# A change to a kernel

A Trainium2 kernel in raw Bass. Each change is traced through the code before it is run; then its result is given, and at the end why.

## The inputs

From the reference program:

~~~python
kernel_name = 'mk_flamingo_gated_d4_seqx_r8_a0c88b'
~~~

The reference program's inputs, by name, type and shape:

~~~text
x: float32 [8, 256, 128]
ctx_1024: float32 [8, 256, 128]
g_xattn: float32 [4]
g_ffn: float32 [4]
L0_xattn_random_features: float32 [8, 32]
L0_ffn_W_qkv: float32 [128, 384]
L0_ffn_b_qkv: float32 [384]
L0_ffn_W_gate: float32 [128, 8]
L0_ffn_b_gate: float32 [8]
L0_ffn_W_experts: float32 [8, 128, 128]
L0_ffn_b_experts: float32 [8, 128]
L1_xattn_Wq: float32 [128, 512]
L1_xattn_Wkv: float32 [128, 1024]
L1_xattn_Wout: float32 [512, 128]
L1_xattn_bout: float32 [128]
L1_ffn_w_router: float32 [128, 8]
L1_ffn_fc1_w: float32 [8, 128, 256]
L1_ffn_fc2_w: float32 [8, 128, 128]
L1_ffn_gate_w: float32 [128, 256]
L1_ffn_up_w: float32 [128, 256]
L1_ffn_down_w: float32 [256, 128]
L2_xattn_Wq: float32 [128, 128]
L2_xattn_bq: float32 [128]
L2_xattn_Wk: float32 [128, 128]
L2_xattn_bk: float32 [128]
L2_xattn_Wv: float32 [128, 128]
L2_xattn_bv: float32 [128]
L2_xattn_Wo: float32 [128, 128]
L2_xattn_bo: float32 [128]
L2_ffn_shared_w1: float32 [128, 512]
L2_ffn_shared_b1: float32 [512]
L2_ffn_shared_w2: float32 [512, 128]
L2_ffn_shared_b2: float32 [128]
L2_ffn_router_w: float32 [128, 8]
L2_ffn_router_b: float32 [8]
L2_ffn_exp_w1: float32 [8, 128, 512]
L2_ffn_exp_b1: float32 [8, 512]
L2_ffn_exp_w2: float32 [8, 512, 128]
L2_ffn_exp_b2: float32 [8, 128]
L3_xattn_Wq: float32 [128, 128]
L3_xattn_bq: float32 [128]
L3_xattn_Wk: float32 [128, 128]
L3_xattn_bk: float32 [128]
L3_xattn_Wv: float32 [128, 128]
L3_xattn_bv: float32 [128]
L3_xattn_Wo: float32 [128, 128]
L3_xattn_bo: float32 [128]
L3_ffn_sim_matrix: float32 [128, 16]
L3_ffn_gates: float32 [16]
L3_ffn_q_proj: float32 [16, 128, 128]
L3_ffn_k_proj: float32 [16, 128, 128]
L3_ffn_v_proj: float32 [16, 128, 128]
L3_ffn_o_proj: float32 [16, 128, 128]
~~~

## The kernel

This version passes the check below. Parts that the changes do not touch are left out, as marked.

~~~python
from contextlib import ExitStack
import numpy as np
import concourse.bass as bass
from concourse import mybir
F32, BF16 = mybir.dt.float32, mybir.dt.bfloat16
ACT = mybir.ActivationFunctionType
ALU = mybir.AluOpType
AX = mybir.AxisListType
NB, T, D = 8, 256, 128
P = 128
NT = T // P
H, HD = 16, 8
PAD = 32
HG = P // PAD
NG = H // HG
M_RF = 32
H1, HD1 = 8, 64
E8, E16 = 8, 16
PARTS = 3
# ... lines 20 to 26 stand in the diff
PACK3 = [("router1", E8), ("fc1", E8 * 2 * D), ("fc2", E8 * D), ("gate_w", 2 * D), ("up_w", 2 * D), ("down_w", 2 * D),
         ("wq2", D), ("wk2", D), ("wv2", 128), ("wo2", 128),
# ... lines 29 to 61 left out
    return sum(n for _, n in pack)
class Counter:
    def __init__(self, sem):
        self.sem, self.total = sem, 0
class Signal:
    def __init__(self, counter, steps):
        self.counter, self.base = counter, counter.total
        counter.total += steps
    def at(self, n):
        return self.counter.sem, self.base + n
    def one(self):
        return self.counter.sem, 1
    def landed(self):
        return self.counter.sem, 16
class Chain:
    def __init__(self, signal):
        self.done, self.n = signal, 0
# ... lines 79 to 87 left out
class Shared:
    def __init__(self, nc, ctx):
        self.nc, self.ctx = nc, ctx
        self.sems, self.bufs, self.w = {}, {}, {}
        self.block_ctx, self.first, self.last, self.lasting = ExitStack(), None, None, -1
        self.psum = [ctx.enter_context(nc.psum_tensor(f"bank{i}", [P, 512], F32)) for i in range(8)]
    def sb(self, name, shape, dtype=F32):
        if name not in self.bufs:
            self.bufs[name] = self.ctx.enter_context(self.nc.sbuf_tensor(name, shape, dtype))
        return self.bufs[name]
# ... lines 98 to 101 left out
        return self.nc.tensor.transpose(out, tile, self.w["ident"])
    def lasting_sem(self, name):
        sem = self.ctx.enter_context(self.nc.semaphore(name))
        self.lasting = max(self.lasting, sem.num)
        return sem
    def sem(self, name, steps):
        if name not in self.sems:
            sem = self.block_ctx.enter_context(self.nc.semaphore(name))
            self.first = sem.num if self.first is None else min(self.first, sem.num)
            self.last = sem.num if self.last is None else max(self.last, sem.num)
            self.sems[name] = Counter(sem)
        return Signal(self.sems[name], steps)
    def end_block(self):
        assert self.first > self.lasting
        self.nc.all_engine_barrier(sems_to_clear=range(self.first, self.last + 1))
        self.block_ctx.close()
        self.sems, self.first, self.last = {}, None, None
class Workspace:
    def __init__(self, k, side):
        self.whole = k.sb(f"work{side}", [P, 4 * NG, T])
        self.kT, self.qT, self.oT, self.extra = (self.whole[:, i * NG:(i + 1) * NG, :] for i in range(4))
        self.work = self.extra.rearrange("p (u j) t -> p u j t", j=NT)
# ... lines 124 to 139 stand in the diff
        self.o = self.oT.rearrange("p (j c) t -> p j (c t)", j=NT)
        self.work = k.sb("top_work", [P, 2, NT, T])
        self.p, self.pT = k.sb("top_p", [P, 2, NT, T])[:, :, :, :], k.sb("top_pT", [P, 2, NT, T])[:, :, :, :]
class Units:
    def units(self, first, count, rounds, tail, closing):
        self.first, self.count, self.rounds = first, count, rounds
# ... lines 146 to 149 left out
    def at(self, s, lag, r):
        u, rest = divmod(s - self.first - r, self.rounds)
        return u - lag if s >= self.first and rest == 0 and 0 <= u - lag < self.count else -1
# ... lines 153 to 157 left out
        self.ring = 1 if self.banks[0] is self.banks[1] else 2
        self.work, self.rest = buf.work, k.sb("top_rest", [P, NT, T])
# ... lines 160 to 238 left out
    def __init__(self, k, side, tag, x, bank):
        self.k, self.x, self.bank = k, x, bank
        self.y, self.yT = k.sb(f"y{side}", [P, NT, D]), k.sb(f"yT{side}", [P, T])
        self.stats, self.mv = k.sb(f"ln_stats{side}", [P, NT, 6]), k.sb(f"ln_mv{side}", [P, NT, 2])
        self.var, self.rstd = k.sb(f"ln_var{side}", [P, NT]), k.sb(f"ln_rstd{side}", [P, NT])
        n = f"ln{side}{tag}_"
        self.chain = Chain(k.sem(n + "dve", 4))
        self.var_ready, self.rstd_ready = k.sem(n + "var_ready", 1), k.sem(n + "rstd_ready", 1)
        self.y_ready, self.turned, self.yT_ready = k.sem(n + "y_ready", 2), k.sem(n + "turned", 2), k.sem(n + "yT_ready", 1)
# ... lines 248 to 257 left out
    def dve_scale(self, dve, before=None):
# ... lines 259 to 276 left out
    RING = 4
    def __init__(self, k, side, x, ctxT, ctx_tok, banks, load, start=None):
        self.name = "performer"
        self.k, self.x, self.ctxT, self.ctx_tok, self.banks, self.load, self.start = k, x, ctxT, ctx_tok, banks, load, start
# ... lines 281 to 283 left out
        self.qf, self.kf, self.q1 = work.qT, work.kT, work.extra
# ... lines 285 to 287 left out
        self.oT = work.oT
# ... lines 289 to 293 left out
        self.q1_ready = k.sem(n + "q1", 16)
        self.a_ps, self.a_copied, self.a_masked = k.sem(n + "a_ps", 16), k.sem(n + "a_copied", 16), k.sem(n + "a_masked", 8)
        self.pv_done, self.oT_copied, self.back = k.sem(n + "pv", 8), k.sem(n + "oT", 4), k.sem(n + "back", 8)
# ... lines 297 to 313 left out
                nc.tensor.matmul(out[g], w["hsum"][:, g * P:(g + 1) * P], self.ksq, start=False,
                                 stop=True).then_inc(*self.proj_ready.one())
# ... lines 316 to 409 left out
            nc.gpsimd.tensor_tensor(v, v, self.k.w["tri"].unsqueeze(1).unsqueeze(1).broadcast_to([P, 2, 2, P]),
                                    ALU.mult).then_inc(*self.a_masked.one())
# ... lines 412 to 444 left out
class HeadsStart(Units):
    def __init__(self, k, side, layer, x, ctxT, banks, tops, before):
        self.name = f"start{layer}"
        self.k, self.x, self.ctxT, self.banks, self.layer, self.tops, self.before = k, x, ctxT, banks, layer, tops, before
# ... lines 449 to 454 stand in the diff
    def pe(self, pe, s):
        nc, w, b, L = self.k.nc, self.k.w, self.banks, self.layer
        if s == 0:
            self.before.wait_banks(pe)
            nc.tensor.matmul(b[2][:, 0:T], w[f"wk{L}"], self.ctxT[:, :], start=True, stop=True).then_inc(*self.proj.one())
# ... lines 460 to 466 left out
        if s == 2:
            pe.wait_ge(*self.ln.yT_ready.at(1))
            nc.tensor.matmul(b[1][:, 0:T], w[f"wq{L}"], self.ln.yT[:, :], start=True, stop=True).then_inc(*self.proj.one())
    def act(self, act, s):
# ... lines 471 to 477 stand in the diff
        if s == 1:
# ... lines 479 to 485 stand in the diff
        if s == 0:
            v = self.tops.heads_v
            self.k.nc.gpsimd.memset(v[:, :, :, HD:HD + 1], 1.0).then_inc(*self.padded.one())
# ... lines 489 to 494 stand in the diff
        if s == 1:
            self.ln.dve_scale(dve)
class HeadsTop(TopSelect):
    def __init__(self, k, layer, banks, tops, topk, before, previous=None, start=None):
        self.name = f"heads{layer}"
        self.previous, self.start = previous, start
        self.k, self.banks, self.topk, self.tops, self.before = k, banks, topk, tops, before
        buf = TopSpace(k)
        self.v, self.p, self.oT = tops.heads_v, buf.p, buf.oT
        self.pT = [buf.pT[:, u, :, :] for u in range(2)] + tops.pT3
        self.nmax = k.sb("top_nmax", [P, H, NT])
# ... lines 506 to 524 stand in the diff
            for u in range(self.ring):
                self.score(pe, u)
        u = self.at(s, 0, 2) + self.ring
        if self.ring <= u < H:
# ... lines 529 to 543 left out
    def pe_pv(self, pe, u):
        g = u // HG
        pe.wait_ge(*self.pT_copied.at(u + HG))
        if g >= 2:
            pe.wait_ge(*self.oT_copied.at(g - 1))
        elif u == 0 and self.previous is not None:
            pe.wait_ge(*self.previous.o_ready.at(self.previous.count))
        for kt in range(NT):
            for i in range(HG):
                mm = self.k.nc.tensor.matmul(self.banks[3][PAD * i:PAD * (i + 1), (g % 2) * T:(g % 2 + 1) * T],
# ... lines 554 to 566 stand in the diff
        u = self.at(s, 2, 0)
        if u >= 0 and u % HG == HG - 1:
            g = u // HG
            act.wait_ge(*self.pv_done.at(g + 1))
            if g == 0 and self.before is not None:
                act.wait_ge(*self.before.back.at(NT))
            self.k.nc.scalar.activation(self.oT[:, g, :], self.banks[3][:, (g % 2) * T:(g % 2 + 1) * T],
# ... lines 574 to 599 stand in the diff
            if u >= 0:
                yield from self.select(dve, u, r)
class HeadsEnd(Units):
    def __init__(self, k, side, layer, x, bank, gate, tops=None, gated=None):
        self.name = f"end{layer}"
        self.tops, self.gated = tops, gated
        self.k, self.x, self.bank, self.layer, self.gate = k, x, bank, layer, gate
        self.oT = TopSpace(k).oT
        self.o, self.otT = k.sb(f"y{side}", [P, NT, D]), k.sb(f"yT{side}", [P, T])
        self.rden = k.sb("top_rden", [P, NT, H])
        n = "end_"
        self.chain = Chain(k.sem(n + "dve", 3))
        self.back, self.o_ready, self.o_turned = k.sem(n + "back", 2), k.sem(n + "o", 2), k.sem(n + "o_turned", 1)
        self.otT_ready, self.out_ps = k.sem(n + "otT", 1), k.sem(n + "out", 1)
        self.units(5, 0, 1, 0, 0)
    def cuts(self, s):
        return 1 if s < NT or s == 4 else 0
    def pe(self, pe, s):
        nc, w, b, L = self.k.nc, self.k.w, self.bank, self.layer
# ... lines 619 to 662 left out
class PlainHeads(Units):
    RING = 4
    def __init__(self, k, side, layer, x, ctxT, banks, tag, gate=None, router=None, before=None, start=None, gated=None):
        self.name = f"heads{layer}"
        self.gated = gated
        self.k, self.x, self.banks, self.layer, self.gate = k, x, banks, layer, gate
        self.before, self.start = before, start
        self.order = "kqv" if ctxT is None else "kvq"
        self.ln = LayerNorm(k, side, tag, x, banks[0])
# ... lines 672 to 678 stand in the diff
        self.rden, self.o = k.sb(f"att_rden{side}", [P, NT, H]), self.ln.y
        self.otT = self.ln.yT
        n = f"att{side}_"
        self.chain = Chain(k.sem(n + "dve", 2 if gate is None else 3))
        self.proj, self.proj_copied = k.sem(n + "proj", 3), k.sem(n + "proj_copied", 3)
        self.scores, self.max_ready, self.exp_done = k.sem(n + "scores", 16), k.sem(n + "max", 16), k.sem(n + "exp", 16)
# ... lines 685 to 691 stand in the diff
        if u == 0:
# ... lines 693 to 704 stand in the diff
        return early if s == 0 else self.order[len(early):] if s == 2 else ""
    def project(self, pe, what):
        nc, w, b, L = self.k.nc, self.k.w, self.banks, self.layer
        if what == "k":
# ... lines 709 to 722 left out
    def pe(self, pe, s):
        nc, w, b, L = self.k.nc, self.k.w, self.banks, self.layer
# ... lines 725 to 732 left out
        for what in self.projected(s):
# ... lines 734 to 801 left out
    def act(self, act, s):
        nc, b, L = self.k.nc, self.banks, self.layer
        if s == 1:
            self.ln.act(act)
        for what in self.projected(s):
            act.wait_ge(*self.proj.at(self.order.index(what) + 1))
            if what == "v":
# ... lines 809 to 822 stand in the diff
            if u >= 2:
                act.wait_ge(*self.pT_ps.at(u - 1))
            for j in range(NT):
                e = nc.scalar.activation(self.p[:, u % 2, j, :], b[u % 2][:, j * T:(j + 1) * T], ACT.Exp,
                                         bias=self.nmax[:, u, j:j + 1])
            e.then_inc(*self.exp_done.one())
        u = self.at(s, 2, 0)
        if u >= 0:
            act.wait_ge(*self.pT_ps.at(u + 1))
            if u >= 4:
                act.wait_ge(*self.pv_done.at(u // HG))
            nc.scalar.activation(self.pT[u % 4], b[2][:, :].rearrange("p (k t) -> p k t", k=NT), ACT.Copy).then_inc(*self.pT_copied.one())
        u = self.at(s, 3, 0)
        if u >= 0 and u % HG == HG - 1:
            g = u // HG
            act.wait_ge(*self.pv_done.at(g + 1))
            nc.scalar.activation(self.oT[:, g, :], b[3][:, (g % 2) * T:(g % 2 + 1) * T], ACT.Copy).then_inc(*self.oT_copied.one())
# ... lines 840 to 860 stand in the diff
            if self.gated is not None:
                dve.wait_ge(*self.gated.chain.done.at(1))
# ... lines 863 to 885 left out
    def __init__(self, k, side, x, ctxT, banks, tops, before, weights=None, wide=None):
        self.name = "start1"
        self.wide = wide
        self.k, self.x, self.ctxT, self.banks, self.tops, self.before, self.weights = k, x, ctxT, banks, tops, before, weights
        self.ln = LayerNorm(k, side, "d", x, banks[0])
        n = "start_"
        self.proj, self.proj_copied, self.padded = k.sem(n + "proj", 10), k.sem(n + "proj_copied", 6), k.sem(n + "padded", 1)
        self.units(3, 0, 1, 0, 0)
# ... lines 894 to 951 left out
    def __init__(self, k, banks, tops, before, previous=None, start=None):
        self.name = "wide"
        self.previous, self.start = previous, start
        self.k, self.banks, self.tops, self.before = k, banks, tops, before
        buf = TopSpace(k)
# ... lines 957 to 960 left out
        self.scores, self.max_ready, self.exp_done = k.sem(n + "scores", 8), k.sem(n + "max", 8), k.sem(n + "exp", 8)
        self.p_ready, self.pT_ps, self.pT_copied = k.sem(n + "p", 8), k.sem(n + "pT_ps", 8), k.sem(n + "pT", 8)
        self.pv_done, self.rden_ready, self.o_ready = k.sem(n + "pv", 8), k.sem(n + "rden", 8), k.sem(n + "o", 8)
# ... lines 964 to 1041 left out
    def __init__(self, k, side, x, banks, gate):
        self.name = "end1"
        self.k, self.x, self.banks, self.gate = k, x, banks, gate
        self.o = TopSpace(k).o
        self.otT = Workspace(k, side).kT.rearrange("p (j a) (b t) -> p j (a b) t", j=NT, t=P)
        n = "end_"
        self.chain = Chain(k.sem(n + "dve", 1))
        self.back, self.otT_ready, self.out_ps = k.sem(n + "back", 2), k.sem(n + "otT", 2), k.sem(n + "out", 1)
        self.units(3, 0, 1, 0, 0)
# ... lines 1051 to 1083 left out
    def __init__(self, k, side, x, bank, gate, rest, tops=None, mix=None):
        self.name = "end1"
        self.tops, self.mix = tops, mix
        self.k, self.x, self.bank, self.gate = k, x, bank, gate
        self.o, self.otT = TopSpace(k).o, rest.rearrange("p (j a) (b t) -> p j (a b) t", j=NT, t=P)
        n = "end_"
        self.chain = Chain(k.sem(n + "dve", 1))
        self.back, self.otT_ready, self.out_ps = k.sem(n + "back", 2), k.sem(n + "otT", 2), k.sem(n + "out", 1)
        self.units(4, 0, 1, 0, 0)
# ... lines 1093 to 1128 left out
    def __init__(self, k, side, tag, kind, lhsT, weight, bias, bank, t_bank=None):
        self.k, self.kind, self.lhsT, self.weight, self.bias, self.bank, self.t_bank = k, kind, lhsT, weight, bias, bank, t_bank
        self.nmax, self.sum = k.sb(f"rt_nmax{side}", [P, NT]), k.sb(f"rt_sum{side}", [P, NT])
# ... lines 1132 to 1142 left out
        self.comb_ready = k.sem(n + "comb", 1)
# ... lines 1144 to 1204 left out
        comb, chosen = self.comb[:, :, 0:E8], self.wk[:, :, 0:E8]
# ... lines 1206 to 1225 left out
    def __init__(self, k, side, x, out, att, banks, gate, stored=None):
        self.name = "linear"
        self.stored = stored
        self.k, self.x, self.out, self.att, self.banks, self.gate = k, x, out, att, banks, gate
        self.yT, self.rt = att.ln.yT, att.rt
# ... lines 1231 to 1235 left out
        self.parts = E8 // self.PART
# ... lines 1237 to 1240 left out
        j, part = divmod(u, self.parts)
# ... lines 1242 to 1306 left out
class WeightedSum:
    def __init__(self, k, side, tag, comb, acc, part):
        self.k, self.comb, self.acc, self.part = k, comb, acc, part
        n = f"sum{side}{tag}_"
        self.taken, self.added = k.sem(n + "taken", 9), k.sem(n + "added", 8)
    def act_first(self, y):
        self.k.nc.scalar.activation(self.acc[:, :, :], y, ACT.Copy).then_inc(*self.taken.one())
    def act_expert(self, act, e, y):
        if e >= 2:
            act.wait_ge(*self.added.at(e - 1))
        for j in range(NT):
            ins = self.k.nc.scalar.activation(self.part[:, e % 2, j, :], y[:, j * D:(j + 1) * D], ACT.Copy,
                                              scale=self.comb[:, j, e:e + 1])
# ... lines 1320 to 1326 left out
class GatedExperts(Units):
    def __init__(self, k, side, x, banks, gate):
        self.name = "gated"
        self.k, self.x, self.banks, self.gate = k, x, banks, gate
        self.ln = LayerNorm(k, side, "a", x, banks[0])
# ... lines 1332 to 1338 stand in the diff
        self.hT_ready, self.y_ps = k.sem(n + "hT", 10), k.sem(n + "y_ps", 9)
        self.N = 2 + E8
        self.units(3, self.N, 1, 3, 1)
    def wait_banks(self, pe):
        pe.wait_ge(*self.hT_ready.at(self.N))
        pe.wait_ge(*self.sum.taken.at(E8 + 1))
# ... lines 1345 to 1436 left out
        self.k, self.x, self.bank, self.gate = k, x, bank, gate
        self.ln = LayerNorm(k, side, "a", x, bank)
        self.rt = Router(k, side, "a", "top", self.ln.yT, "router1", None, bank)
        self.th, self.hT = rest[:, 0, :], rest[:, 1:3, :]
        self.sum = WeightedSum(k, side, "a", self.rt.comb, rest[:, 3, :].rearrange("p (j d) -> p j d", j=NT),
                               rest[:, 4:6, :].rearrange("p e (j d) -> p e j d", j=NT))
# ... lines 1443 to 1543 left out
class GeluExperts(Units):
    SLOTS = 3
    def __init__(self, k, side, tag, x, banks, gate, w2_slots, slots_free=None):
# ... lines 1547 to 1550 left out
        self.k, self.x, self.banks, self.gate = k, x, banks, gate
        self.ln = LayerNorm(k, side, tag, x, banks[0])
# ... lines 1553 to 1559 stand in the diff
        self.N = 1 + E8
        self.units(3, self.N, 2, 4, 1)
    def wait_banks(self, pe):
        pe.wait_ge(*self.hT_ready.at(self.N * FF2))
        pe.wait_ge(*self.sum.taken.at(E8 + 1))
# ... lines 1565 to 1648 left out
    def sync(self, sp):
# ... lines 1650 to 1652 left out
        for u in range(self.N):
# ... lines 1654 to 1658 left out
            sp.dma_start(self.w2_slots[u % self.SLOTS], self.k.experts_dram[:, (self.N + u) * n:(self.N + u + 1) * n]).then_inc(*self.w2_in[u % self.SLOTS].landed())
class MixedAttention(Units):
    SUM = 6
    def __init__(self, k, side, x, batch, bank, gate):
        self.name = "mixed"
        self.k, self.x, self.batch, self.bank, self.gate = k, x, batch, bank, gate
# ... lines 1665 to 1667 left out
        self.m8, self.none, self.ngm = k.sb("mix_m8", [P, NT, 8]), k.sb("mix_none", [P, NT]), k.sb("mix_ngm", [P, NT])
# ... lines 1669 to 1676 stand in the diff
        n = "mix_"
# ... lines 1678 to 1680 left out
        self.turned, self.wT_ready, self.parts_ready = k.sem(n + "turned", 1), k.sem(n + "wT", 1), k.sem(n + "parts", 4)
        self.wb_ps, self.wb_ready, self.z_ready = k.sem(n + "wb_ps", 8), k.sem(n + "wb", 8), k.sem(n + "z", 8)
        self.qkv_ps, self.qkv_copied = k.sem(n + "qkv_ps", 2), k.sem(n + "qkv", 3)
        self.scores, self.max_ready, self.exp_done, self.p_ready = k.sem(n + "scores", 1), k.sem(n + "max", 1), k.sem(n + "exp", 2), k.sem(n + "p", 2)
        self.pT_ps, self.pT_copied, self.o_ps, self.o_copied = k.sem(n + "pT_ps", 1), k.sem(n + "pT", 1), k.sem(n + "o_ps", 1), k.sem(n + "o", 1)
        self.zo2_ready, self.out_ps, self.x_done = k.sem(n + "zo2", 8), k.sem(n + "out", 1), k.sem(n + "x_done", 2)
# ... lines 1687 to 1918 left out
    def __init__(self, *args):
        super().__init__(*args)
        self.zp_ready, self.zo_ready = self.k.sem("mix_zp", 2), self.k.sem("mix_zo", 6)
        self.home = [*self.k.psum[0:7], self.bank]
        self.v_bank, self.s_bank, self.t_bank = self.k.psum[4:7]
        self.steps = 13
# ... lines 1925 to 2070 left out
    def __init__(self, k, i, tops, weights=None, load_here=False, rest=None, mix=None, loads=None, wide=None):
        self.k, self.batch, b = k, i, k.psum[0:4]
        self.load_here = load_here
        x, self.ctxT, self.load = k.x[i % 3], k.ctxT[i % 3], k.sem("load", 48) if load_here else loads and loads.load
        att = PlainHeads(k, "P", 0, k.x_in, None, b, "b", router=("prob", "gate0", "bgate0"))
        self.linear = LinearExperts(k, "P", k.x_in, x, att, b, 4, mix and mix.stored)
        self.start = WideStart(k, "P", x, self.ctxT, b, tops, self.linear, weights, wide)
        self.stages = [Performer(k, "P", k.x_in, self.ctxT, k.ctx_tok, b, self.load, rest and rest.start), att, self.linear, self.start]
# ... lines 2079 to 2082 left out
    def __init__(self, k, i, first=None, rest=None):
        self.k, self.batch, self.load, self.first, self.rest = k, i, k.sem("load", 48), first, rest
# ... lines 2085 to 2098 left out
    def __init__(self, k, i, tops=None, gated=None):
        self.end = HeadsEnd(k, "M", 3, k.x[i % 3], k.psum[7], 3, tops, gated)
        kind = MixedAttentionInManyBanks if i == NB - 1 else MixedAttention
        self.mix = kind(k, "M", k.x[i % 3], i, k.psum[7], 7)
        self.stages = [self.end, self.mix]
# ... lines 2104 to 2106 left out
    def __init__(self, k, dram, weights_in):
        self.k, self.dram, self.weights_in = k, dram, weights_in
# ... lines 2109 to 2114 left out
    def __init__(self, k, top_banks, tops, before, previous=None, start=None):
        self.top = WideTop(k, top_banks, tops, before, previous, start)
        self.stages = [self.top]
class Chunk2(Chunk):
    def __init__(self, k, i, tops):
        x, ctxT, b = k.x[i % 3], k.ctxT[i % 3], k.psum[0:4]
        self.end, gated = WideEnd(k, "P", x, b, 1), GatedExperts(k, "P", x, b, 5)
        self.gelu = GeluExperts(k, "P", "c", x, b, 6, tops.spare)
        self.stages = [self.end, gated, PlainHeads(k, "P", 2, x, ctxT, b, "b", gate=2, before=gated), self.gelu,
                       HeadsStart(k, "P", 3, x, ctxT, b, tops, self.gelu)]
# ... lines 2125 to 2127 left out
    def __init__(self, k, i, tops=None, mix=None):
        x, spare = k.x[i % 3], k.sb("mix_rest", [P, 8, T])
        self.end = WideEndInOneBank(k, "M", x, k.psum[7], 1, k.sb("mix_z", [P, E16, T])[:, 0:4, :], tops, mix)
        self.gated = GatedInOneBank(k, "M", x, k.psum[7], 5, spare)
        self.stages = [self.end, self.gated]
class RestOfChunk2(Chunk):
    def __init__(self, k, i, tops, start, slots_free, gated):
        x, ctxT, b = k.x[i % 3], k.ctxT[i % 3], k.psum[0:4]
        self.gelu = GeluExperts(k, "P", "a", x, b, 6, tops.spare, slots_free)
        self.start = HeadsStart(k, "P", 3, x, ctxT, b, tops, self.gelu)
        self.stages = [PlainHeads(k, "P", 2, x, ctxT, b, "b", gate=2, start=start, gated=gated), self.gelu, self.start]
# ... lines 2139 to 2141 left out
    def __init__(self, k, top_banks, tops, before, previous=None, start=None):
        self.top = HeadsTop(k, 3, top_banks, tops, 32, before, previous, start)
        self.stages = [self.top]
# ... lines 2145 to 2201 left out
def flamingo(nc, dram):
    with ExitStack() as ctx:
# ... lines 2204 to 2231 left out
        k.bq_scaled = {f"bq{L}": k.sb(f"bq{L}_scaled", [P, 1]) for L in (0, 2, 3)}
        all_ctx, sq = k.sb("mix_wb", [P, E16, T]), k.tops[0].whole
# ... lines 2234 to 2240 stand in the diff
            "simn_in", "simn", "load")}
        preset, chain = setup_sems["preset"], Chain(Signal(Counter(setup_sems["dve"]), 2))
        least_ready, least_row, least1_ready, least_bc = (setup_sems[n] for n in ("least", "least_row", "least1", "least_bc"))
        g_ps, gates_ps, gates_th, simsq_ready, sim_ps, simn_in, simn_ready = (
            setup_sems[n] for n in ("g_ps", "gates_ps", "gates_th", "simsq", "sim_ps", "simn_in", "simn"))
        lg, pr_both = k.sb("mix_lg", [P, NT, E16 + 6]), [k.sb(f"rt_pr{side}", [P, NT, E8 + 6]) for side in "PM"]
        combP, parts = k.sb("rt_combP", [P, NT, P]), k.sb("mix_parts", [P, NT, P], BF16)
        heads_v = k.sb("att_vP", [P, NT, H, PAD])
        with nc.Block() as block:
            @block.sync
            def _(sp):
                sp.dma_start(ctx16, dram["ctx"].rearrange("(p n) d -> p (n d)", p=P)).then_inc(all_ctx_in, 16)
                sp.dma_start(row[:, :], dram["rows"]).then_inc(rows_in, 16)
                for name, pack in FIRST:
                    sp.dma_start(k.bufs[name][:, :], dram[name]).then_inc(weights_in[name], 16)
                load_batch(k, sp, 0, Signal(Counter(setup_sems["load"]), 48))
                sp.wait_ge(setup_sems["load"], 3 * 16)
                for name, pack in FIRST:
# ... lines 2259 to 2264 stand in the diff
                    nc.gpsimd.memset(pr[:, :, E8:], SENT).then_inc(preset, 1)
                nc.gpsimd.memset(combP[:, :, E8:E8 + 1], 1.0).then_inc(preset, 1)
                nc.gpsimd.memset(combP[:, :, E8 + 1:], 0.0).then_inc(preset, 1)
# ... lines 2268 to 2274 stand in the diff
            def _(dve):
# ... lines 2276 to 2281 left out
                v.tensor_reduce(least1[:, :], k.psum[0][0:1, 0:P], AX.X, ALU.min).then_inc(least1_ready, 1)
                dve.wait_ge(least_bc, 1)
# ... lines 2284 to 2292 left out
                for L in (0, 2, 3):
                    v.tensor_scalar(k.bq_scaled[f"bq{L}"][:, :], k.w[f"bq{L}"], HD ** -0.5, None, ALU.mult)
            @block.tensor
            def _(pe):
                pe.wait_ge(weights_in["const"], 16)
# ... lines 2298 to 2309 stand in the diff
                nc.scalar.activation(k.ident16[:, :], k.w["ident"], ACT.Copy)
                nc.scalar.activation(k.part_rows16[:, :], k.w["part_rows"], ACT.Copy)
                act.wait_ge(g_ps, 1)
                nc.scalar.activation(k.tg[:, :], k.psum[2][:, 0:8], ACT.Tanh)
                act.wait_ge(gates_ps, 1)
                nc.scalar.activation(th[:, :], k.psum[3][:, 0:E16], ACT.Tanh, scale=0.5).then_inc(gates_th, 1)
# ... lines 2316 to 2324 left out
        wide, rest, mix, loads = None, None, None, None
        lanes, syncs = {"Q": [], "P": [], "M": []}, []
        for i in range(2, NB):
            first = FirstOfChunk2(k, i - 1, wide and wide.top, mix and mix.mix)
# ... lines 2329 to 2346 left out
def kernel(**inputs):
# ... lines 2348 to 2360 left out
    hsum = np.zeros((NG, HG, HD, NG, HG, PAD), f)
    for g in range(NG):
        for h in range(HG):
            rf[g, h, :, g, h, :] = a["L0_xattn_random_features"]
# ... lines 2365 to 2371 stand in the diff
        "part_rows": np.concatenate([np.tile(np.eye(E16, dtype=f), (PARTS, 1)), np.zeros((P - PARTS * E16, E16), f)]),
# ... lines 2373 to 2403 left out
    dram = {n[3:]: nc.dram_tensor(n, v.shape, F32, kind="ExternalInput").ap() for n, v in arrays.items()}
    dram["out"] = nc.dram_tensor("out_x", (NB * T, D), F32, kind="ExternalOutput").ap()
# ... lines 2406 to 2408 left out
~~~

## The check

Each version is built for the chip and then run in the instruction-level simulator with its race detector on. The run must end, and the outputs must be finite and agree with the reference within bounds. A version can fail by a data race, a semaphore race, a deadlock, NaN or inf, wrong values, a read of memory that it has not written, or a refusal by the build. The simulator fills memory that was never written with NaN and refuses most reads of bytes that still belong to an earlier tile.

## Change 1, to the kernel above

~~~diff
--- before.py
+++ after.py
@@ -20,7 +20,7 @@
 FF2 = 4
 SENT, GONE = -1.0e38, -3.0e38
 RF_SCALE = float(D) ** -0.25
-CONST = [("ident", 128), ("tri", 128), ("ones", 128), ("hsum", NG * 128), ("head_rows", H), ("group_rows", HG), ("group_eps", HG), ("part_rows", E16),
+CONST = [("ident", 128), ("tri", 128), ("hsum", NG * 128), ("head_rows", H), ("group_rows", HG), ("group_eps", HG), ("part_rows", E16),
          ("sim", E16), ("bq0", 1), ("bk0", 1), ("bq2", 1), ("bk2", 1), ("bq3", 1), ("bk3", 1)]
 PACK1 = [("rf", NG * 128), ("wq0", D), ("wk0", D), ("wv0", 128), ("gate0", E8), ("exp0", E8 * D), ("bias0", D)]
 PACK2 = [("wq1", H1 * HD1), ("wk1", H1 * HD1), ("wv1", H1 * HD1), ("wo1", 4 * D)]
@@ -124,16 +124,39 @@
         self.part = self.oT[:, 0:2, :].rearrange("p e (j d) -> p e j d", j=NT)
         self.v = k.sb(f"att_v{side}", [P, NT, H, PAD])
         self.p, self.pT = k.sb(f"att_p{side}", [P, 2, NT, T])[:, :, :, :], k.sb(f"att_pT{side}", [P, 2, NT, T])[:, :, :, :]
+LANDED = 2 * PARTS * 16
+def split(k, pool, source, parts, done, first):
+    k.nc.gpsimd.tensor_tensor(source, source, parts[:, 0, :], ALU.subtract).then_inc(*done.one())
+    pool.wait_ge(*done.at(first + 1))
+    k.nc.gpsimd.tensor_copy(parts[:, 1, :], source).then_inc(*done.one())
+    pool.wait_ge(*done.at(first + 2))
+    k.nc.gpsimd.tensor_tensor(parts[:, 2, :], source, parts[:, 1, :], ALU.subtract).then_inc(*done.one())
+class HeadStack:
+    def __init__(self, parts, ring, n):
+        self.k_parts, self.q_parts = (parts[:, i, :, :] for i in range(2))
+        self.ring, self.slots = n, ring
+    def keys(self, u):
+        return self.slots[0:PARTS * PARTS * HD, u % self.ring, 0, :]
+    def queries(self, u, j):
+        return self.slots[0:PARTS * PARTS * HD, u % self.ring, 1, j * P:(j + 1) * P]
+    def load(self, eng, u, stacked):
+        rows = slice(u * HD, (u + 1) * HD)
+        for a in range(PARTS):
+            at, slot = slice(a * PARTS * HD, (a + 1) * PARTS * HD), u % self.ring
+            eng.dma_start(self.slots[at, slot, 0, :], self.k_parts[rows, :, :]).then_inc(*stacked[slot].landed())
+            eng.dma_start(self.slots[at, slot, 1, :], self.q_parts[rows, a:a + 1, :].broadcast_to([HD, PARTS, T])).then_inc(*stacked[slot].landed())
 class TopSet:
     def __init__(self, k, lane):
-        self.whole = k.sb(f"top_qk{lane}", [P, 2 * NG, T])
+        self.whole = k.sb(f"top_qk{lane}", [P, 2 * NG + 1, T])
         self.kT, self.qT = self.whole[:, 0:NG, :], self.whole[:, NG:2 * NG, :]
         self.v = k.sb(f"top_v{lane}", [P, NT * H1 * (HD1 + 1)])
         self.wide_v = self.v.rearrange("p (j h c) -> p j h c", j=NT, h=H1)
         self.heads_v = self.v[:, 0:NT * H * PAD].rearrange("p (j h c) -> p j h c", j=NT, h=H)
-        self.k3, self.q3, self.q1 = self.kT[:, 0, :], self.kT[:, 1, :], self.qT[:, 2:4, :]
+        last = self.whole[:, 2 * NG - 2:2 * NG + 1, :].rearrange("p a t -> p (a t)").bitcast(BF16)
+        self.stack = HeadStack(last.rearrange("p (w i t) -> p w i t", w=2, i=PARTS),
+                               self.kT[:, 0:2, :].rearrange("p a t -> p (a t)").bitcast(BF16).rearrange("p (u w t) -> p u w t", u=2, w=2), 2)
         self.pT3 = [self.kT[:, 2:4, :], self.qT[:, 0:2, :]]
-        self.spare = [t.rearrange("p a t -> p (a t)") for t in self.pT3 + [self.q1]]
+        self.spare = [t.rearrange("p a t -> p (a t)") for t in self.pT3 + [self.qT[:, 2:4, :]]]
 class TopSpace:
     def __init__(self, k):
         self.oT = k.sb("top_o", [P, NG, T])
@@ -449,6 +472,9 @@
         self.ln = LayerNorm(k, side, "d", x, banks[0])
         n = "start_"
         self.proj, self.proj_copied, self.padded = k.sem(n + "proj", 3), k.sem(n + "proj_copied", 3), k.sem(n + "padded", 2)
+        p, stack = Workspace(k, side).p, tops.stack
+        self.k32, self.q32, self.k_parts, self.q_parts = p[:, 0, 0, :], p[:, 0, 1, :], stack.k_parts, stack.q_parts
+        self.leading, self.split = k.sem(n + "leading", 2), k.sem(n + "split", 2 * PARTS)
         self.units(3, 0, 1, 0, 0)
     def cuts(self, s):
         return LayerNorm.CUTS if s == 0 else 0
@@ -471,7 +497,8 @@
         nc, w, b, L = self.k.nc, self.k.w, self.banks, self.layer
         if s == 0:
             act.wait_ge(*self.proj.at(1))
-            nc.scalar.activation(self.tops.k3, b[2][:, 0:T], ACT.Identity, bias=w[f"bk{L}"]).then_inc(*self.proj_copied.one())
+            nc.scalar.activation(self.k32, b[2][:, 0:T], ACT.Identity, bias=w[f"bk{L}"]).then_inc(*self.leading.one())
+            nc.scalar.activation(self.k_parts[:, 0, :], b[2][:, 0:T], ACT.Identity, bias=w[f"bk{L}"]).then_inc(*self.proj_copied.one())
             act.wait_ge(*self.proj.at(2))
             nc.scalar.activation(self.tops.heads_v[:, :, :, 0:HD], b[3][:, 0:NT * D].rearrange("p (j h d) -> p j h d", j=NT, d=HD),
                                  ACT.Copy).then_inc(*self.proj_copied.one())
@@ -479,7 +506,9 @@
             self.ln.act(act)
         if s == 2:
             act.wait_ge(*self.proj.at(3))
-            nc.scalar.activation(self.tops.q3, b[1][:, 0:T], ACT.Identity, bias=self.k.bq_scaled[f"bq{L}"][:, :],
+            scaled = self.k.bq_scaled[f"bq{L}"][:, :]
+            nc.scalar.activation(self.q32, b[1][:, 0:T], ACT.Identity, bias=scaled, scale=HD ** -0.5).then_inc(*self.leading.one())
+            nc.scalar.activation(self.q_parts[:, 0, :], b[1][:, 0:T], ACT.Identity, bias=scaled,
                                  scale=HD ** -0.5).then_inc(*self.proj_copied.one())
             act.wait_ge(*self.proj_copied.at(3))
     def pool(self, pool, s):
@@ -489,6 +518,13 @@
             self.k.nc.gpsimd.memset(v[:, :, :, HD + 1:], 0.0).then_inc(*self.padded.one())
             self.ln.pool(pool)
             pool.wait_ge(*self.padded.at(2))
+            pool.wait_ge(*self.leading.at(1))
+            pool.wait_ge(*self.proj_copied.at(1))
+            split(self.k, pool, self.k32, self.k_parts, self.split, 0)
+        if s == 2:
+            pool.wait_ge(*self.leading.at(2))
+            pool.wait_ge(*self.proj_copied.at(3))
+            split(self.k, pool, self.q32, self.q_parts, self.split, PARTS)
     def dve(self, dve, s):
         if s == 0:
             yield from self.ln.dve_stats(dve)
@@ -506,19 +542,17 @@
         n = "top_"
         self.scores, self.max_ready, self.exp_done = k.sem(n + "scores", 16), k.sem(n + "max", 16), k.sem(n + "exp", 16)
         self.pT_ps, self.pT_copied, self.p_ready = k.sem(n + "pT_ps", 16), k.sem(n + "pT", 16), k.sem(n + "p", 16)
-        self.pv_done, self.oT_copied, self.q1_ready = k.sem(n + "pv", 4), k.sem(n + "oT", 4), k.sem(n + "q1", 16)
+        self.pv_done, self.oT_copied, self.stacked = k.sem(n + "pv", 4), k.sem(n + "oT", 4), [k.sem(f"{n}stack{i}", LANDED * H // 2) for i in range(2)]
         self.top_buffers(k, buf, n, H, topk // 8)
         self.units(1, H, topk // 8, 5, 0)
     def score(self, pe, u):
-        pe.wait_ge(*self.q1_ready.at(u + 1))
-        if u == 0 and self.start is not None:
-            pe.wait_ge(*self.start.proj_copied.at(3))
+        pe.wait_ge(*self.stacked[u % 2].at(LANDED * (u // 2 + 1)))
         self.score_banks_free(pe, u)
         if u >= self.ring:
             pe.wait_ge(*self.exp_done.at(u - self.ring + 1))
         for j in range(NT):
-            mm = self.k.nc.tensor.matmul(self.banks[u % 2][:, j * T:(j + 1) * T], self.tops.q1[:, u % 2, j * P:(j + 1) * P],
-                                         self.tops.k3, start=True, stop=True)
+            mm = self.k.nc.tensor.matmul(self.banks[u % 2][:, j * T:(j + 1) * T], self.tops.stack.queries(u, j),
+                                         self.tops.stack.keys(u), start=True, stop=True)
         mm.then_inc(*self.scores.one())
     def pe(self, pe, s):
         if s == 0:
@@ -554,13 +588,24 @@
                                              self.v[:, kt, u + i, :], self.pT[i][:, kt, :],
                                              start=(kt == 0), stop=(kt == NT - 1))
         mm.then_inc(*self.pv_done.one())
+    def stack(self, act, u):
+        if u >= 2:
+            act.wait_ge(*self.scores.at(u - 1))
+        self.tops.stack.load(act, u, self.stacked)
     def act(self, act, s):
+        if s == 0:
+            if self.start is not None:
+                act.wait_ge(*self.start.split.at(2 * PARTS))
+            for u in range(2):
+                self.stack(act, u)
         u = self.at(s, 1, 1)
         if u >= 0:
             self.exp_rest(act, u)
         u = self.at(s, 0, 1)
         if u >= 0:
             self.exp_scores(act, u)
+            if u + 2 < H:
+                self.stack(act, u + 2)
         u = self.at(s, 1, 3)
         if u >= 0:
             self.copy_pT(act, u)
@@ -574,26 +619,13 @@
                                         ACT.Copy).then_inc(*self.oT_copied.one())
             if g == NG - 1:
                 act.wait_ge(*self.oT_copied.at(NG))
-    def pool_q1(self, pool, u):
-        if u >= 2:
-            pool.wait_ge(*self.scores.at(u - 1))
-        self.k.nc.gpsimd.tensor_scalar(self.tops.q1[:, u % 2, :], self.tops.q3, self.k.w["head_rows"][:, u:u + 1], 1.0,
-                                       ALU.mult, ALU.mult).then_inc(*self.q1_ready.one())
     def pool(self, pool, s):
-        if s == 0:
-            if self.start is not None:
-                pool.wait_ge(*self.start.proj_copied.at(3))
-            for u in range(2):
-                self.pool_q1(pool, u)
         u = self.at(s, 0, 0)
         if u >= 0:
             self.negative_max(pool, u)
         u = self.at(s, 1, 2)
         if u >= 0:
             self.keep_top(pool, u)
-        u = self.at(s, 0, 0) + 2
-        if 2 <= u < H:
-            self.pool_q1(pool, u)
     def dve(self, dve, s):
         for r in range(self.rounds):
             u = self.at(s, 0, r)
@@ -672,7 +704,10 @@
         self.rt = None if router is None else Router(k, side, "a", router[0], self.ln.yT, *router[1:], banks[0], banks[3])
         self.kvT = self.ln.yT if ctxT is None else ctxT
         buf = Workspace(k, side)
-        self.kT, self.qT, self.q1 = buf.kT[:, 0, :], buf.kT[:, 1, :], buf.qT
+        self.stack = HeadStack(buf.kT.rearrange("p a t -> p (a t)").bitcast(BF16)[:, 0:2 * PARTS * T].rearrange(
+            "p (w i t) -> p w i t", w=2, i=PARTS), buf.qT.rearrange("p a t -> p (a t)").bitcast(BF16).rearrange(
+            "p (u w t) -> p u w t", u=self.RING, w=2), self.RING)
+        self.k32, self.q32 = buf.p[:, 0, 0, :], buf.p[:, 0, 1, :]
         self.v, self.p, self.oT = buf.v, buf.p, buf.oT
         self.pT = [t[:, u, :, :] for t in (buf.pT, buf.work) for u in range(2)]
         self.nmax = k.sb(f"att_tiny{side}", [P, NT, H]).rearrange("p j h -> p (j h)").rearrange("p (h j) -> p h j", j=NT)
@@ -685,7 +720,8 @@
         self.pT_ps, self.pT_copied = k.sem(n + "pT_ps", 16), k.sem(n + "pT", 16)
         self.pv_done, self.oT_copied, self.back = k.sem(n + "pv", 4), k.sem(n + "oT", 4), k.sem(n + "back", 1)
         self.o_ready, self.o_turned, self.otT_ready = k.sem(n + "o", 2), k.sem(n + "o_turned", 0 if gate is None else 1), k.sem(n + "otT", 0 if gate is None else 1)
-        self.out_ps, self.q1_ready = k.sem(n + "out", 0 if gate is None else 1), k.sem(n + "q1", 16)
+        self.out_ps, self.stacked = k.sem(n + "out", 0 if gate is None else 1), [k.sem(f"{n}stack{i}", LANDED * H // self.RING) for i in range(self.RING)]
+        self.leading, self.split = k.sem(n + "leading", 2), k.sem(n + "split", 2 * PARTS)
         closing = 0 if gate is None else 6
         self.units(4, H, 1, 3, closing)
     def score(self, pe, u):
@@ -693,12 +729,12 @@
             pe.wait_ge(*self.proj_copied.at(3))
             if self.rt is not None:
                 pe.wait_ge(*self.rt.e_ready.at(1))
-        pe.wait_ge(*self.q1_ready.at(u + 1))
+        pe.wait_ge(*self.stacked[u % self.RING].at(LANDED * (u // self.RING + 1)))
         if u >= 2:
             pe.wait_ge(*self.exp_done.at(u - 1))
         for j in range(NT):
-            mm = self.k.nc.tensor.matmul(self.banks[u % 2][:, j * T:(j + 1) * T], self.q1[:, u % self.RING, j * P:(j + 1) * P],
-                                         self.kT, start=True, stop=True)
+            mm = self.k.nc.tensor.matmul(self.banks[u % 2][:, j * T:(j + 1) * T], self.stack.queries(u, j),
+                                         self.stack.keys(u), start=True, stop=True)
         mm.then_inc(*self.scores.one())
     def projected(self, s):
         early = self.order[0:2] if self.order == "kvq" else ""
@@ -809,14 +845,25 @@
                 e = nc.scalar.activation(self.v[:, :, :, 0:HD], b[1][:, 0:NT * D].rearrange("p (j h d) -> p j h d", j=NT, d=HD),
                                          ACT.Copy)
             elif what == "k":
-                e = nc.scalar.activation(self.kT, b[2][:, 0:T], ACT.Identity, bias=self.k.w[f"bk{L}"])
+                bias = self.k.w[f"bk{L}"]
+                nc.scalar.activation(self.k32, b[2][:, 0:T], ACT.Identity, bias=bias).then_inc(*self.leading.one())
+                e = nc.scalar.activation(self.stack.k_parts[:, 0, :], b[2][:, 0:T], ACT.Identity, bias=bias)
             else:
-                e = nc.scalar.activation(self.qT, b[3][:, 0:T], ACT.Identity, bias=self.k.bq_scaled[f"bq{L}"][:, :], scale=HD ** -0.5)
+                bias = self.k.bq_scaled[f"bq{L}"][:, :]
+                nc.scalar.activation(self.q32, b[3][:, 0:T], ACT.Identity, bias=bias, scale=HD ** -0.5).then_inc(*self.leading.one())
+                e = nc.scalar.activation(self.stack.q_parts[:, 0, :], b[3][:, 0:T], ACT.Identity, bias=bias, scale=HD ** -0.5)
             e.then_inc(*self.proj_copied.one())
         if self.rt is not None and s == 3:
             self.rt.act_exp(act)
         if self.rt is not None and s == 5:
             self.rt.act_turn(act)
+        if s == 3:
+            act.wait_ge(*self.split.at(2 * PARTS))
+            for u in range(3):
+                self.load_stack(act, u)
+        u = self.at(s, 0, 0) + 3
+        if 3 <= u < H:
+            self.load_stack(act, u)
         u = self.at(s, 1, 0)
         if u >= 0:
             act.wait_ge(*self.max_ready.at(u + 1))
@@ -840,21 +887,19 @@
         if self.close(s) == 3:
             act.wait_ge(*self.o_turned.at(1))
             nc.scalar.activation(self.otT[:, :], b[2][:, 0:T], ACT.Copy).then_inc(*self.otT_ready.one())
-    def pool_q1(self, pool, u):
+    def load_stack(self, act, u):
         if u >= self.RING:
-            pool.wait_ge(*self.scores.at(u - self.RING + 1))
-        self.k.nc.gpsimd.tensor_scalar(self.q1[:, u % self.RING, :], self.qT, self.k.w["head_rows"][:, u:u + 1], 1.0,
-                                       ALU.mult, ALU.mult).then_inc(*self.q1_ready.one())
+            act.wait_ge(*self.scores.at(u - self.RING + 1))
+        self.stack.load(act, u, self.stacked)
     def pool(self, pool, s):
         if s == 0:
             self.ln.pool(pool)
-        if s == 2:
-            pool.wait_ge(*self.proj_copied.at(self.order.index("q") + 1))
-            for u in range(3):
-                self.pool_q1(pool, u)
-        u = self.at(s, 0, 0) + 3
-        if 3 <= u < H:
-            self.pool_q1(pool, u)
+        for what in self.projected(s):
+            if what != "v":
+                first, number = ("k", "q").index(what), self.order.index(what)
+                pool.wait_ge(*self.leading.at(first + 1))
+                pool.wait_ge(*self.proj_copied.at(number + 1))
+                split(self.k, pool, (self.k32, self.q32)[first], (self.stack.k_parts, self.stack.q_parts)[first], self.split, PARTS * first)
     def dve(self, dve, s):
         nc = self.k.nc
         if s == 0:
@@ -1332,7 +1377,7 @@
         self.rt = Router(k, side, "a", "top", self.ln.yT, "router1", None, banks[2])
         buf = Workspace(k, side)
         self.th, self.hT = buf.p[:, 0, :, :], buf.p[:, 1, :, :]
-        self.sum = WeightedSum(k, side, "a", self.rt.comb, k.sb(f"moe_acc{side}", [P, NT, D]), buf.part)
+        self.sum = WeightedSum(k, side, "a", self.rt.comb, buf.extra[:, 0, :].rearrange("p (j d) -> p j d", j=NT), buf.part)
         n = f"moe{side}_"
         self.chain = Chain(k.sem(n + "dve", 1))
         self.h_ps, self.th_ready, self.u_ready = k.sem(n + "h_ps", 10), k.sem(n + "th", 10), k.sem(n + "u", 10)
@@ -1553,7 +1598,7 @@
         self.rt = Router(k, side, tag, "renorm", self.ln.yT, "router2", "br2", banks[2], banks[3])
         buf = Workspace(k, side)
         self.hT = [buf.kT, buf.qT]
-        self.sum = WeightedSum(k, side, tag, self.rt.comb, k.sb(f"moe_acc{side}", [P, NT, D]), buf.part)
+        self.sum = WeightedSum(k, side, tag, self.rt.comb, buf.extra[:, 0, :].rearrange("p (j d) -> p j d", j=NT), buf.part)
         n = f"gelu{side}_"
         self.chain = Chain(k.sem(n + "dve", 1))
         self.h_ps, self.hT_ready, self.y_ps = k.sem(n + "h_ps", 18), k.sem(n + "hT", 36), k.sem(n + "y_ps", 9)
@@ -1669,8 +1714,9 @@
         self.gt, self.act_mask, self.wt = k.sb("mix_gt", [P, NT, E16]), k.sb("mix_mask", [P, NT, E16]), k.sb("mix_wt", [P, NT, E16])
         self.sum = k.sb("mix_sum", [P, NT])
         self.parts, self.left = k.sb("mix_parts", [P, NT, P], BF16), k.sb("mix_left", [P, NT, E16])
-        self.wT, self.wb, self.zT = k.sb("mix_wT", [P, T], BF16), k.sb("mix_wb", [P, E16, T]), k.sb("mix_z", [P, E16, T])
+        self.wb, self.zT = k.sb("mix_wb", [P, E16, T]), k.sb("mix_z", [P, E16, T])
         rest = k.sb("mix_rest", [P, 8, T])
+        self.wT = rest[:, 5, :].bitcast(BF16)[:, 0:T]
         self.qT, self.kT, self.oT, self.p, self.pT = rest[:, 0, :], rest[:, 1, :], rest[:, 2, :], rest[:, 4:6, :], rest[:, 6:8, :]
         self.v, self.sq = (rest[:, i, :].rearrange("p (j d) -> p j d", j=NT) for i in (3, 4))
         self.nmax, self.den, self.rden = k.sb("mix_nmax", [P, NT]), k.sb("mix_den", [P, NT]), k.sb("mix_rden", [P, NT])
@@ -2234,7 +2280,7 @@
         ctx16, sq16 = all_ctx[:, 0:8, :].rearrange("p a b -> p (a b)"), sq[:, 0:8, :].rearrange("p a b -> p (a b)")
         head_sq, least = Workspace(k, "P").p[:, 0, 0, :], k.sb("setup_least", [P, 1])
         least1, simsq, simn = k.sb("setup_least1", [1, 1]), *(k.sb("mix_gt", [P, NT, E16])[:, i, :] for i in range(2))
-        th = k.sb("mix_wt", [P, NT, E16])[:, 0, :]
+        th, ones = k.sb("mix_wt", [P, NT, E16])[:, 0, :], k.sb("top_p", [P, 2, NT, T])[:, 0, 0, 0:P]
         setup = ctx.enter_context(ExitStack())
         setup_sems = {n: setup.enter_context(nc.semaphore(f"setup_{n}")) for n in (
             "preset", "dve", "least", "least_row", "least1", "least_bc", "g_ps", "gates_ps", "gates_th", "simsq", "sim_ps",
@@ -2259,6 +2305,7 @@
                     sp.wait_ge(weights_in[name], 16)
             @block.gpsimd
             def _(pool):
+                nc.gpsimd.memset(ones, 1.0).then_inc(preset, 1)
                 nc.gpsimd.memset(k.half[:, :], -0.5).then_inc(preset, 1)
                 nc.gpsimd.memset(lg[:, :, E16:], SENT).then_inc(preset, 1)
                 for pr in pr_both:
@@ -2268,7 +2315,7 @@
                 nc.gpsimd.memset(parts[:, :, PARTS * E16:], 0.0).then_inc(preset, 1)
                 nc.gpsimd.memset(heads_v[:, :, :, HD:HD + 1], 1.0).then_inc(preset, 1)
                 nc.gpsimd.memset(heads_v[:, :, :, HD + 1:], 0.0).then_inc(preset, 1)
-                pool.wait_ge(preset, 1)
+                pool.wait_ge(preset, 2)
                 pool.wait_ge(simn_in, 1)
                 nc.gpsimd.tensor_tensor(simn[:, :], simsq[:, :], k.half[:, :], ALU.pow).then_inc(simn_ready, 1)
             @block.vector
@@ -2298,12 +2345,13 @@
                 pe.wait_ge(least_ready, 1)
                 k.turn(k.psum[0][0:1, 0:P], least[:, :]).then_inc(least_row, 1)
                 pe.wait_ge(least1_ready, 1)
-                nc.tensor.matmul(k.psum[1][:, 0:1], k.w["ones"][0:1, :], least1[:, :], start=True, stop=True).then_inc(least_bc, 1)
+                pe.wait_ge(preset, 1)
+                nc.tensor.matmul(k.psum[1][:, 0:1], ones[0:1, :], least1[:, :], start=True, stop=True).then_inc(least_bc, 1)
                 pe.wait_ge(rows_in, 16)
-                nc.tensor.matmul(k.psum[2][:, 0:8], k.w["ones"][0:1, :], k.w["g"], start=True, stop=True).then_inc(g_ps, 1)
-                nc.tensor.matmul(k.psum[3][:, 0:E16], k.w["ones"][0:1, :], k.w["gates"], start=True, stop=True).then_inc(gates_ps, 1)
+                nc.tensor.matmul(k.psum[2][:, 0:8], ones[0:1, :], k.w["g"], start=True, stop=True).then_inc(g_ps, 1)
+                nc.tensor.matmul(k.psum[3][:, 0:E16], ones[0:1, :], k.w["gates"], start=True, stop=True).then_inc(gates_ps, 1)
                 pe.wait_ge(simsq_ready, 1)
-                nc.tensor.matmul(k.psum[4][:, 0:E16], k.w["ones"], simsq[:, :], start=True, stop=True).then_inc(sim_ps, 1)
+                nc.tensor.matmul(k.psum[4][:, 0:E16], ones, simsq[:, :], start=True, stop=True).then_inc(sim_ps, 1)
             @block.scalar
             def _(act):
                 act.wait_ge(weights_in["const"], 16)
@@ -2365,7 +2413,7 @@
             hsum[g, h, :, g, h, :] = -0.5 * RF_SCALE
     w_qkv, b_qkv = a["L0_ffn_W_qkv"], a["L0_ffn_b_qkv"]
     parts = {
-        "ident": np.eye(P, dtype=f), "tri": np.triu(np.ones((P, P), f)), "ones": np.ones((P, P), f),
+        "ident": np.eye(P, dtype=f), "tri": np.triu(np.ones((P, P), f)),
         "hsum": hsum.reshape(D, -1), "head_rows": np.kron(np.eye(H, dtype=f), np.ones((HD, 1), f)),
         "group_rows": np.kron(np.eye(HG, dtype=f), np.ones((PAD, 1), f)),
         "group_eps": np.kron(np.eye(HG, dtype=f), np.full((PAD, 1), 1e-4, f)),
~~~

### Trace

1. Hunks in order.
- `CONST` loses `ones`.
- `TopSet.whole` grows from 8 to 9 rows of T. `split`, `HeadStack` and `LANDED` are new; `k3`, `q3`, `q1` go.
- `HeadsStart` gains `k32`, `q32`, `leading` (2) and `split` (6), with two more ACT writes and two Pool splits.
- `HeadsTop` replaces `q1_ready` and Pool masking by ACT DMAs on two `stacked` semaphores.
- `PlainHeads` does the same with a ring of 4.
- Both expert sums move from `moe_acc` to `buf.extra[:, 0, :]`.
- `wT` moves into `mix_rest` row 5.
- Setup makes `ones` by memset in `top_p`; `preset` waits change; the host array loses `ones`.

2. Shapes of `HeadStack`. In `TopSet`, rows 6 to 8 give 3·256 fp32 = 1536 bf16 = 2·3·256. The slots use `kT[:, 0:2]`: 512 fp32 = 1024 bf16 = 2·2·256. In `PlainHeads`, kT has 2048 bf16 and the first 1536 are taken; qT has 2048 = 4·2·256. `parts` and slots are disjoint in both. `pT3` holds rows 2 to 5, disjoint from both too.

3. Arithmetic. For block a, the destination is 24 partitions by 256 and the source is `k_parts[rows, :, :]`, 8 by 3 by 256. In element order, destination row 3d+i holds key part i of feature d. The query source `[rows, a:a+1, :].broadcast_to([HD, PARTS, T])` puts query part a in rows 3d+0..2. Over a = 0..2 that is 72 rows and all nine products per feature. Both sides move 6144 elements. The source partition is dim 0 and the destination partition is dim 0, so the DMA partition rule holds; a source may repeat. Whether the builder accepts two APs of unequal rank and equal count is not shown by the printed lines. The matmul reads partitions 0:72, bf16 on both sides, into fp32 PSUM, 256 columns per half bank: legal.

4. Does `split` read stale Pool data? The subtraction writes `source` and increments; `pool.wait_ge(*done.at(first + 1))` precedes the copy; `first + 2` precedes the last subtraction. The second call starts at 3: its first wait is 4, which needs the third key operation and the first query operation. All operands are SBUF. The inputs are covered by `leading.at(1)` with `proj_copied.at(1)` and by `leading.at(2)` with `proj_copied.at(3)`. In `PlainHeads` with order "kvq", q has number 2, wait 3; with "kqv", q waits 2. k comes before q in both, so `leading` counts match.

5. Semaphore values for HeadsTop: six DMAs of 16 make 96 = `LANDED`. Heads 0 and 1 wait for 96 each, head 8 on slot 0 waits for 480, head 15 on slot 1 for 768 = `LANDED * H // 2`. Can a later load of a slot fill an earlier count? `stack(act, u)` waits for `scores.at(u - 1)`, head u-2 scored, and that matmul had waited for its full count. No mixture is possible. The Trainium skill (DMA: Bandwidth & Descriptors) says only the full increment means landed; the wait asks for all six full increments.

6. PlainHeads: heads 0..2 load at s=3, head 3 at s=4, head 4 at s=5 after `scores.at(1)`, head 15 at s=16 after `scores.at(12)`. Final value per slot is 4·96 = 384, as declared. Does ACT at s=3 block something that PE needs first? `rt.act_exp` is issued before the stack wait, and the old score already waited for `e_ready`, so the order closes.

7. HeadsTop progress: `exp_scores(u)` runs at round 1 of unit u, followed by `stack(u + 2)` needing score u. With ring 1 or 2, score u+ring is issued at round 2, whose stack was loaded earlier or in round 1. No cycle. At s=0 ACT now waits for `start.split.at(2 * PARTS)`. PE already waited at its s=0 for `proj_copied.at(3)` of the same start, so PE had to issue start step 2 first. The ACT and Pool merge lies in lines left out; a different merge cannot be assumed.

8. The removed PE wait on `proj_copied.at(3)` also covered `heads_v`. Now ACT v copy is before `proj_copied` 3, Pool waits for it, split reaches 6, ACT waits, DMA lands, PE waits. The padding passes through `padded.at(2)` on Pool, then the same chain.

9. Do the new HeadsStart writes in rows 6 to 8 hit `spare[2]`, the gelu w2 slot? `self.before.wait_banks(pe)` asks `taken.at(E8 + 1)`, so every y was copied and every w2 matmul was done before the k projection. ACT writes after `proj.at(1)`. Slots 0:2 of kT, formerly k3 and q3, are now written later than before.

10. k32 and q32 in `p`. Gated uses `p` for th and hT; `hT_ready.at(self.N)` and `taken` 9 close those reads where `before` is waited; PlainHeads' own bank wait is in lines left out. In PlainHeads the first `exp` into `p` comes at s=5, after ACT waited for split 6 at s=3. After HeadsStart, a following Performer reaches `p` only through its LayerNorm, whose Pool work queues after the split (Pool is strict FIFO by the Trainium skill, PSUM page).

11. The last operation of the query split is not waited for by Pool itself. If HeadsStart ends a block, is it finished before `all_engine_barrier` clears `split` and the next block's DMA reads? The printed setup has `bq_scaled` and `ident16` writes with no increment at all, used in later blocks, so a block end there must order plain completions unless omitted lines do. The end lines of later blocks are left out. A risk remains, without a printed line that makes it a fault.

12. `acc` in `extra[:, 0, :]` is 256 fp32, the right size. Part lies in oT rows 0:2. Gelu's first y copy follows its y matmul, behind the PE reads of `pT` slots in `work`. Gated's acc is read before the LayerNorm that leads to q and to the first exp, so `pT` in `work` comes later.

13. `wT` in row 5 overlaps `p`. The probabilities need qkv, which needs z, which needs all wb matmuls from `wT`. The row-4 `sq` is apart. The reads are finished by data dependence.

14. Setup: the `ones` memset is Pool's first increment, and PE waits for `preset` 1. `half` is second and its reader now waits for 2. `least_bc` and the other matmuls follow that wait. `head_sq` is in `att_p`, not `top_p`. Other uses of `w["ones"]` would be in omitted lines.

15. Space: each top set gains 1 KiB; `ones` frees 512 bytes, `mix_wT` 512, and `moe_acc` 1 KiB if nothing omitted keeps it. Growth is small.

16. Weighing: the riskiest access is ACT's DMA read of `q_parts`, closed in one block by `act.wait_ge(*self.start.split.at(2 * PARTS))` and across blocks only by the barrier. Second are the unequal AP ranks. No printed line makes a fault certain, and every traced count closes. The forecast is that it passes.

Verdict before the run: it passes the check (chance of passing: 69 in 100).

### Result

The version passed the check.

## Why change 1 passed

A near version failed with a semaphore race:

~~~text
SemaphoreRace: PE (I-314) waits for semaphore $149 attP_stack >= 96, which can be met by Activation (I-657) (incremented it to 16), Activation (I-658) (incremented it to 32), Activation (I-659) (incremented it to 48), Activation (I-660) (incremented it to 64), Activation (I-661) (incremented it to 80), Activation (I-662) (incremented it to 96) and also by Activation (I-661) (incremented it to 80), Activation (I-662) (incremented it to 96), Activation (I-663) (incremented it to 112), Activation (I-664) (incremented it to 128), Activation (I-665) (incremented it to 144), Activation (I-666) (incremented it to 160): on hardware the wait may pass after either.
~~~

From that version to this one:

~~~diff
--- before.py
+++ after.py
@@ -144,6 +144,6 @@
         for a in range(PARTS):
             at, slot = slice(a * PARTS * HD, (a + 1) * PARTS * HD), u % self.ring
-            eng.dma_start(self.slots[at, slot, 0, :], self.k_parts[rows, :, :]).then_inc(*stacked.landed())
-            eng.dma_start(self.slots[at, slot, 1, :], self.q_parts[rows, a:a + 1, :].broadcast_to([HD, PARTS, T])).then_inc(*stacked.landed())
+            eng.dma_start(self.slots[at, slot, 0, :], self.k_parts[rows, :, :]).then_inc(*stacked[slot].landed())
+            eng.dma_start(self.slots[at, slot, 1, :], self.q_parts[rows, a:a + 1, :].broadcast_to([HD, PARTS, T])).then_inc(*stacked[slot].landed())
 class TopSet:
     def __init__(self, k, lane):
@@ -543,9 +543,9 @@
         self.scores, self.max_ready, self.exp_done = k.sem(n + "scores", 16), k.sem(n + "max", 16), k.sem(n + "exp", 16)
         self.pT_ps, self.pT_copied, self.p_ready = k.sem(n + "pT_ps", 16), k.sem(n + "pT", 16), k.sem(n + "p", 16)
-        self.pv_done, self.oT_copied, self.stacked = k.sem(n + "pv", 4), k.sem(n + "oT", 4), k.sem(n + "stack", LANDED * H)
+        self.pv_done, self.oT_copied, self.stacked = k.sem(n + "pv", 4), k.sem(n + "oT", 4), [k.sem(f"{n}stack{i}", LANDED * H // 2) for i in range(2)]
         self.top_buffers(k, buf, n, H, topk // 8)
         self.units(1, H, topk // 8, 5, 0)
     def score(self, pe, u):
-        pe.wait_ge(*self.stacked.at(LANDED * (u + 1)))
+        pe.wait_ge(*self.stacked[u % 2].at(LANDED * (u // 2 + 1)))
         self.score_banks_free(pe, u)
         if u >= self.ring:
@@ -721,5 +721,5 @@
         self.pv_done, self.oT_copied, self.back = k.sem(n + "pv", 4), k.sem(n + "oT", 4), k.sem(n + "back", 1)
         self.o_ready, self.o_turned, self.otT_ready = k.sem(n + "o", 2), k.sem(n + "o_turned", 0 if gate is None else 1), k.sem(n + "otT", 0 if gate is None else 1)
-        self.out_ps, self.stacked = k.sem(n + "out", 0 if gate is None else 1), k.sem(n + "stack", LANDED * H)
+        self.out_ps, self.stacked = k.sem(n + "out", 0 if gate is None else 1), [k.sem(f"{n}stack{i}", LANDED * H // self.RING) for i in range(self.RING)]
         self.leading, self.split = k.sem(n + "leading", 2), k.sem(n + "split", 2 * PARTS)
         closing = 0 if gate is None else 6
@@ -730,5 +730,5 @@
             if self.rt is not None:
                 pe.wait_ge(*self.rt.e_ready.at(1))
-        pe.wait_ge(*self.stacked.at(LANDED * (u + 1)))
+        pe.wait_ge(*self.stacked[u % self.RING].at(LANDED * (u // self.RING + 1)))
         if u >= 2:
             pe.wait_ge(*self.exp_done.at(u - 1))
~~~

The riskiest place is the count that PE takes before it reads a stacked slot. Head 0 needs six DMAs, 6 · 16 = 96, and ACT issues heads 0 to 2 of `PlainHeads` back to back at s = 3.

The passing version gives each slot its own semaphore: `.then_inc(*stacked[slot].landed())`, with PE waiting for `LANDED * (u // self.RING + 1)`. A slot is loaded again only after `act.wait_ge(*self.scores.at(u - self.RING + 1))`. The matmul behind that count had itself waited for the slot's full previous total, so two heads' loads never climb on one counter together. `HeadsTop` does the same with two slots and `scores.at(u - 1)`.

The near version put every head on one `stack` semaphore. Its message names `attP_stack >= 96` met by I-657 to I-662, or by I-661 to I-666: by position, likely two of head 0's DMAs and four of head 1's. PE could then read a slot whose other four loads had not landed.

The deciding rule comes from the message. The Trainium skill (DMA: Bandwidth & Descriptors) agrees: DMAs in flight that share a semaphore can fill each other's count, so each in-flight slot needs its own. The near version on a chip: not run.

The trace in hindsight. Step 5 decided it: it asked whether a later load could fill an earlier count and closed that with `scores.at(u - 1)` for the ring of 2. Step 6 recounts for the ring of 4: head 4 waits for `scores.at(1)`, head 15 for `scores.at(12)`, total 4 · 96 = 384; it does not repeat the mixture argument.



The result settles, for the build and simulator, the unequal AP ranks of step 3 and the barrier doubt of step 11. Steps 7, 10, 11, 12 and 13 leaned on left-out lines or on inferred order; step 14 left other uses of `w["ones"]` open, and the build succeeded. Step 10 drew on Pool's FIFO queue, which is issue order and gives no barrier between Q7 cores.

To carry over. When several DMAs per slot replace one compute write and loads for several slots are in flight, check that each slot has its own semaphore and that a slot's reload waits for a reader that had waited for the slot's full earlier total.
